# A change to a kernel

A Trainium2 kernel in raw Bass. Each change is traced through the code before it is run; then its result is given, and at the end why.

## The inputs

The reference program's inputs, by name, type and shape:

~~~text
x: float32 [128, 128, 2048]
cond_128: float32 [128, 128]
fside_S_0: float32 [128]
L0_cond_W0: float32 [128, 128]
L0_cond_b0: float32 [128]
L0_cond_W1: float32 [128, 128]
L0_cond_b1: float32 [128]
L0_cond_W2: float32 [128, 8]
L0_cond_b2: float32 [8]
L0_cond_weight: float32 [8, 128, 128, 1]
L0_cond_bias_k: float32 [8, 128]
L1_cond_weight: float32 [128, 32, 9]
L1_cond_c_weight: float32 [128, 128]
L2_cond_W0: float32 [128, 128]
L2_cond_b0: float32 [128]
L2_cond_W1: float32 [128, 128]
L2_cond_b1: float32 [128]
L2_cond_W2: float32 [128, 8]
L2_cond_b2: float32 [8]
L2_cond_weight: float32 [8, 128, 128, 1]
L2_cond_bias_k: float32 [8, 128]
L3_cond_weight: float32 [128, 32, 9]
L3_cond_c_weight: float32 [128, 128]
~~~

## The kernel

This version passes the check below. Parts that the changes do not touch are left out, as marked.

~~~python
import concourse.bass as bass
from concourse import mybir
from contextlib import ExitStack
def build_cond_resid(nc, x, small, mix_w, mix_b, conv_w, consts, scratch, out):
    fp32 = mybir.dt.float32
    f32r = mybir.dt.float32r
    ALU = mybir.AluOpType
    ACT = mybir.ActivationFunctionType
    AX_X = mybir.AxisListType.X
    B, C, T = x.shape
    PH = 4
    G = 4
    CG = C // G
    N = T // PH
    OFF = 3
    K = mix_b.shape[0]
    NL = 4
    HALO = N + 2
    SHIFTS = OFF * PH
    HIGH, LOW = 0, 1
    MIXES, CONVS = (0, 2), (1, 3)
    FIRST = 5 * 128 + 4 + 4 * K
    COLUMN, WIDTH = (0, 1, G + 1, G + 2), (1, G, 1, G)
    ctx = ExitStack()
    with ctx:
        def sb(name, shape, dt=fp32):
            return ctx.enter_context(nc.sbuf_tensor(name, shape, dt))
        def sem(name):
            return ctx.enter_context(nc.semaphore(name))
        x_t = sb("x_t", [128, G, N])
        xp = sb("xp", [128, 2, G, N], f32r)
        y1 = sb("y1", [128, 2, PH, HALO], f32r)
        y2 = sb("y2", [128, 2, G, N], f32r)
# ... lines 34 to 37 left out
        mix_sb = {l: sb(f"mix_sb{l}", [128, C, K + 1]) for l in MIXES}
        prod = {l: sb(f"prod{l}", [128, C, K + 1]) for l in MIXES}
        m_sum = {l: sb(f"m_sum{l}", [128, C]) for l in MIXES}
        m_own = {l: sb(f"m_own{l}", [128, 2, C], f32r) for l in MIXES}
        m_parts = {l: sb(f"m_parts{l}", [128, G, 2, C], f32r) for l in MIXES}
        bias = [sb(f"bias{l}", [128, WIDTH[l]]) for l in range(NL)]
        conv_raw = {l: sb(f"conv_raw{l}", [128, SHIFTS * 128]) for l in CONVS}
        conv_parts = {l: sb(f"conv_parts{l}", [128, 2, SHIFTS, 128], f32r) for l in CONVS}
        bias_table = sb("bias_table", [128, B, sum(WIDTH)])
        att_table = sb("att_table", [128, B, len(MIXES), K + 1])
        ps = ctx.enter_context(nc.psum_tensor("ps", [128, 8, N], fp32))
        consts_sb = sb("consts_sb", [128, 160])
        ident = consts_sb[:, 0:128]
        ident_g = consts_sb[:, 128:160]
        def flat(tile, pattern):
            return tile[:].rearrange(f"lane {pattern} -> lane ({pattern})")
        room = sb("room", [128, small.shape[1]])
# ... lines 55 to 65 left out
        emb_sb = part_of([128, B])
        mlp_w_sb = part_of([128, 4, 128])
        mlp_b_sb = part_of([128, 4])
        w2_sb = part_of([128, 2, K])
        b2_sb = part_of([128, 2, K])
        assert taken[0] == FIRST
        ctx_w_sb = part_of([128, 2, G, 128])
        side_sb = part_of([128, G])
        assert taken[0] == small.shape[1]
        mix_b_sb = sb("mix_b_sb", [K, 2, 128])
        hidden0 = sb("hidden0", [128, 2, B])
        hidden1 = sb("hidden1", [128, 2, B])
        att_sb = sb("att_sb", [128, 2, K])
        att_t = sb("att_t", [K, 2, B])
# ... lines 80 to 83 left out
        first_in, ctx_in, mix_b_in = sem("first_in"), sem("ctx_in"), sem("mix_b_in")
        mix_in = {l: sem(f"mix_in{l}") for l in MIXES}
        conv_in = {l: sem(f"conv_in{l}") for l in CONVS}
        hid0_mm, ctx_mm, hid1_mm = sem("hid0_mm"), sem("ctx_mm"), sem("hid1_mm")
        logit_mm, att_mm, att_t_mm, mix_b_mm = sem("logit_mm"), sem("att_mm"), sem("att_t_mm"), sem("mix_b_mm")
        hid0_set, hid1_set, expo_set = sem("hid0_set"), sem("hid1_set"), sem("expo_set")
        conv_high_set, mix_b_read = sem("conv_high_set"), sem("mix_b_read")
        table_act, table_dve = sem("table_act"), sem("table_dve")
        dve_chain = sem("dve_chain")
        logits_set, ctx_read, att_set = sem("logits_set"), sem("ctx_read"), sem("att_set")
        att_t_set = sem("att_t_set")
        conv_ident_set, conv_set = sem("conv_ident_set"), sem("conv_set")
        scaled = {l: sem(f"scaled{l}") for l in MIXES}
        summed = {l: sem(f"summed{l}") for l in MIXES}
        own_high = {l: sem(f"own_high{l}") for l in MIXES}
        own_set = {l: sem(f"own_set{l}") for l in MIXES}
        stored = {l: sem(f"stored{l}") for l in MIXES}
        spare_set, ones_set, zeros_set = sem("spare_set"), sem("ones_set"), sem("zeros_set")
        x_in = sem("x_in")
        m_in = {l: sem(f"m_in{l}") for l in (0, 2)}
        shuffled = [sem(f"shuffled{p}") for p in range(PH)]
        out_done = sem("out_done")
        mm = [sem(f"mm{l}") for l in range(NL)]
        x_high_set, x_low_set = sem("x_high_set"), sem("x_low_set")
# ... lines 108 to 113 left out
        def steps(step):
            for i in range(-1, 3):
                step(i, False)
# ... lines 117 to 119 left out
        def has(i, inner, lag):
            return inner or 0 <= i - lag < B
        def nth(j, k):
            return 4 * j + k + 1
        def is_last(i):
            return i - 2 == B - 1
        def by_phase(q):
            return ps[:, q, :].rearrange("c (m p) -> c p m", p=PH)
        def last_out(g, p):
            return flat(x_t, "g n")[CG * g:CG * (g + 1), :].rearrange("c (n p) -> c p n", p=PH)[:, p, :]
        def segment(part, q):
            return y1[:, part, :, 1 + q * (N // PH):1 + (q + 1) * (N // PH)]
        block = ctx.enter_context(nc.Block())
        @block.sync
        def _(sp):
            def load_x(j):
                for q in range(G):
                    sp.dma_start(x_t[CG * q:CG * (q + 1)],
                                 x[j].rearrange("(g c) (q n) -> q c g n", g=G, q=G)[q]).then_inc(x_in, 16)
            def store_matrix(layer, j):
                sp.wait_ge(own_set[layer], j + 1)
                sp.dma_start(scratch[layer // 2][bass.ds(j, 1)].rearrange("s c w o -> (s c) (w o)"),
                             flat(m_own[layer], "w o").bitcast(fp32)).then_inc(stored[layer], 16)
            def load_matrix(layer, j, first):
                if not first and layer == 0:
                    sp.wait_ge(mm[layer], 4 * j)
                sp.wait_ge(stored[layer], 16 * (j + 1))
                if not first and layer == 2:
                    sp.wait_ge(mm[layer], 4 * j)
                for q in range(G):
                    sp.dma_start(m_parts[layer][CG * q:CG * (q + 1)].rearrange("c g w o -> c g (w o)").bitcast(fp32),
                                 scratch[layer // 2][bass.ds(j, 1)].rearrange("s (g c) w o -> (s c) g (w o)", g=G)).then_inc(m_in[layer], 16)
            sp.dma_start(room[:, 0:FIRST], small[:, 0:FIRST]).then_inc(first_in, 16)
            sp.dma_start(consts_sb[:], consts).then_inc(first_in, 16)
            load_x(0)
            sp.dma_start(conv_raw[1][:], conv_w[0]).then_inc(conv_in[1], 16)
            sp.dma_start(mix_sb[0][:], mix_w[0]).then_inc(mix_in[0], 16)
            sp.dma_start(mix_b_sb[:], mix_b).then_inc(mix_b_in, 16)
            sp.dma_start(room[:, FIRST:], small[:, FIRST:]).then_inc(ctx_in, 16)
            sp.dma_start(mix_sb[2][:], mix_w[1]).then_inc(mix_in[2], 16)
            sp.dma_start(conv_raw[3][:], conv_w[1]).then_inc(conv_in[3], 16)
            store_matrix(0, 0)
            def step(i, inner):
                if has(i, inner, 1) and (inner or i > 1):
                    load_matrix(2, i - 1, False)
                if has(i, inner, -1):
                    load_matrix(0, i + 1, not inner and i == -1)
                if has(i, inner, 3):
                    sp.wait_ge(in_time_set, 4 * (i - 2))
                    sp.dma_start(out[i - 3], o_t[:]).then_inc(out_done, 16)
                if not inner and i == -1:
                    sp.wait_ge(x_low_set, 4)
                    load_x(1)
                if not inner and i == 0:
                    store_matrix(2, 0)
                    load_matrix(2, 0, True)
                if has(i, inner, -2):
                    store_matrix(0, i + 2)
                if has(i, inner, 2) and (inner or not is_last(i)):
                    for g in range(G // 2):
                        sp.wait_ge(phases_set, nth(i - 2, g))
                        for p in range(PH):
                            sp.dma_start(o_ch[CG * g:CG * (g + 1), p, :], o_ph[CG * p:CG * (p + 1), g, :]).then_inc(shuffled[p], 16)
                if has(i, inner, 0) and (inner or i != 0):
                    store_matrix(2, i)
                if has(i, inner, -2) and (inner or i != -1):
                    sp.wait_ge(x_low_set, 4 * (i + 2))
                    load_x(i + 2)
                if not inner and is_last(i):
                    for g in range(G):
                        sp.wait_ge(out_act, 2 * (g + 1))
                        sp.wait_ge(out_dve, 2 * (g + 1))
                        sp.dma_start(out[i - 2][CG * g:CG * (g + 1)],
                                     flat(x_t, "g n")[CG * g:CG * (g + 1)]).then_inc(out_done, 16)
            steps(step)
            with sp.Fori(3, B - 2) as i:
                step(i, True)
            last_steps(step)
            sp.wait_ge(out_done, 16 * (B - 1 + G))
        @block.tensor
        def _(pe):
            pe.wait_ge(first_in, 32)
            for l in range(2):
                nc.tensor.matmul(ps[:, l, 0:B], mlp_w_sb[:, 2 * l, :], emb_sb, start=True, stop=True).then_inc(hid0_mm, 1)
            for l in range(2):
                pe.wait_ge(hid0_set, l + 1)
                nc.tensor.matmul(ps[:, 2 + l, 0:B], mlp_w_sb[:, 2 * l + 1, :], hidden0[:, l, :], start=True, stop=True).then_inc(hid1_mm, 1)
            for l in range(2):
                pe.wait_ge(hid1_set, l + 1)
                nc.tensor.matmul(ps[:, 4 + l, 0:K], hidden1[:, l, :], w2_sb[:, l, :], start=True, stop=True).then_inc(logit_mm, 1)
            for l in range(2):
                pe.wait_ge(att_set, l + 1)
                for k in range(K):
                    last = nc.tensor.matmul(ps[:, 6 - 2 * l + k // 4, k % 4 * B:(k % 4 + 1) * B],
                                            att_sb[:, l, k:k + 1].broadcast_to([128, 128]), ident, start=True, stop=True)
                    if k % 4 == 3:
                        last.then_inc(att_mm, 1)
            for l in range(2):
                nc.tensor.matmul(ps[0:K, l, 0:B], att_sb[:, l, :], ident, start=True, stop=True).then_inc(att_t_mm, 1)
            def keep_busy(bank, times):
                for _ in range(times):
                    nc.tensor.matmul(ps[:, bank, :], xp[:, HIGH, 0, 0:128], xp[:, HIGH, 0, :], start=True, stop=True)
            pe.wait_ge(mix_b_in, 16)
            for l in range(2):
                pe.wait_ge(att_t_set, l + 1)
                nc.tensor.matmul(ps[:, 2 + l, 0:B], mix_b_sb[:, l, :], att_t[:, l, :], start=True, stop=True).then_inc(mix_b_mm, 1)
            pe.wait_ge(ctx_in, 16)
            pe.wait_ge(table_act, 1)
            pe.wait_ge(table_dve, 1)
            for l in range(2):
                for g in range(G):
                    last = nc.tensor.matmul(ps[:, 6 + l, g * B:(g + 1) * B], ctx_w_sb[:, l, g, :], emb_sb, start=True, stop=True)
                last.then_inc(ctx_mm, 1)
            pe.wait_ge(x_high_set, 1)
            keep_busy(0, 10)
            pe.wait_ge(mix_b_read, 2)
            PASSES = ((HIGH, HIGH), (HIGH, LOW), (LOW, HIGH))
            MIX, CONV = G * len(PASSES), SHIFTS * len(PASSES)
            ROUNDS = 2 * (MIX + CONV)
            LAG = 3
            def mix(layer, j, t, k, src, wait_src, wait_bank):
                rows = slice(CG * t, CG * (t + 1))
                g, n = divmod(k, len(PASSES))
                m, a = PASSES[n]
                if t == 0 and k == 0:
                    pe.wait_ge(m_in[layer], 16 * G * (j + 1))
                if t == 0 and n == 0:
                    pe.wait_ge(wait_src, nth(j, g))
                if k == 0:
                    wait_bank(t)
                ins = nc.tensor.matmul(ps[:, t, :], m_parts[layer][rows, g, m, :], src[rows, a, g, :],
                                       start=(k == 0), stop=(k == MIX - 1))
                if k == MIX - 1:
                    ins.then_inc(mm[layer], 1)
            def conv(layer, j, t, k, src, wait_src, wait_bank):
                rows = slice(CG * t, CG * (t + 1))
                s, n = divmod(k, len(PASSES))
                p_in, q = divmod(s, OFF)
                w, a = PASSES[n]
                if t == 0 and n == 0 and q == 0:
                    wait_src(p_in)
                if k == 0:
                    wait_bank(t)
                ins = nc.tensor.matmul(ps[:, 4 + t, :], conv_parts[layer][rows, w, PH * q + p_in, :], src[rows, a, p_in, q:q + N],
                                       start=(k == 0), stop=(k == CONV - 1))
                if k == CONV - 1:
                    ins.then_inc(mm[layer], 1)
            def tile_round(i, inner, t, r):
                now, last, before = has(i, inner, 0), has(i, inner, 1), has(i, inner, 2)
                def free0(q):
                    if inner or i >= 2:
                        pe.wait_ge(low_set[2], nth(i - 2, q))
                def free3(g):
                    if last:
                        pe.wait_ge(low_set[1], nth(i - 1, g))
                    elif before:
                        pe.wait_ge(phases_set, nth(i - 3, g))
                def free2(p):
                    if now:
                        pe.wait_ge(low_set[0], nth(i, p))
                    elif last:
                        pe.wait_ge(low_set[2], nth(i - 2, p))
                def free1(g):
                    if before:
                        pe.wait_ge(phases_set, nth(i - 2, g))
                    elif last:
                        pe.wait_ge(low_set[1], nth(i - 1, g))
                def ready3(p):
                    if p == 0 and not inner and i == 2:
                        pe.wait_ge(conv_set, 2)
                    pe.wait_ge(low_set[2], nth(i - 2, p))
                def ready1(p):
                    if p == 0:
                        if not inner and i == 0:
                            pe.wait_ge(zeros_set, 1)
                            pe.wait_ge(conv_set, 1)
                            pe.wait_ge(table_act, 2)
                            pe.wait_ge(table_dve, 2)
                            pe.wait_ge(ctx_read, 2)
                        pe.wait_ge(low_set[0], nth(i, G - 1))
                if r < MIX:
                    if now:
                        mix(0, i, t, r, xp, x_low_set, free0)
                elif r < MIX + CONV:
                    if before:
                        conv(3, i - 2, t, r - MIX, y3, ready3, free3)
                elif r < 2 * MIX + CONV:
                    if last:
                        mix(2, i - 1, t, r - MIX - CONV, y2, low_set[1], free2)
                elif now:
                    conv(1, i, t, r - 2 * MIX - CONV, y1, ready1, free1)
            def step(i, inner):
                if not inner and i == 0:
                    for r in range(MIX):
                        for t in range(G):
                            tile_round(0, False, t, r)
                for r in range(ROUNDS):
                    for t in range(G):
                        own = r - LAG * t
                        if not inner and i == 0 and own < MIX:
                            continue
                        if own >= 0:
                            tile_round(i, inner, t, own)
                        elif inner or i >= 0:
                            tile_round(i - 1, inner, t, own + ROUNDS)
# ... lines 325 to 329 left out
        def _(act):
            act.wait_ge(spare_set, 1)
            nc.scalar.activation(spare[:], spare[:], ACT.Gelu)
            act.wait_ge(first_in, 32)
            for l in range(2):
                act.wait_ge(hid0_mm, l + 1)
                nc.scalar.activation(hidden0[:, l, :], ps[:, l, 0:B], ACT.Gelu, bias=mlp_b_sb[:, 2 * l:2 * l + 1]).then_inc(hid0_set, 1)
            for l in range(2):
                act.wait_ge(hid1_mm, l + 1)
                nc.scalar.activation(hidden1[:, l, :], ps[:, 2 + l, 0:B], ACT.Gelu,
                                     bias=mlp_b_sb[:, 2 * l + 1:2 * l + 2]).then_inc(hid1_set, 1)
            for l in range(2):
                act.wait_ge(logits_set, l + 1)
                nc.scalar.activation(expo[:, l, :], logits[:, l, :], ACT.Exp, bias=neg_max[:, l:l + 1],
                                     accum_out=total[:, l:l + 1]).then_inc(expo_set, 1)
            def conv_high_part(layer):
                act.wait_ge(conv_ident_set, layer // 2 + 1)
                nc.scalar.copy(flat(conv_parts[layer], "w s m")[:, 0:SHIFTS * 128], conv_raw[layer][:]).then_inc(conv_high_set, 1)
            def att_rows(l):
                act.wait_ge(att_mm, 2 * l + 1)
                nc.scalar.copy(att_table[:, :, l, 0:4].rearrange("c j k -> c k j"),
                               ps[:, 6 - 2 * l, :].rearrange("c (k j) -> c k j", k=4)).then_inc(table_act, 1)
            def x_high(j, first):
                act.wait_ge(x_in, 16 * G * (j + 1))
                if not first:
                    act.wait_ge(mm[0], 4 * j)
                for g in range(G):
                    nc.scalar.copy(xp[:, HIGH, g, :], x_t[:, g, :]).then_inc(x_high_set, 1)
            att_rows(0)
            x_high(0, True)
            conv_high_part(1)
            att_rows(1)
            for l in range(2):
                act.wait_ge(mix_b_mm, l + 1)
                nc.scalar.copy(bias_table[:, :, COLUMN[2 * l]], ps[:, 2 + l, 0:B]).then_inc(mix_b_read, 1)
            for l in range(2):
                act.wait_ge(ctx_mm, l + 1)
                for g in range(G):
                    last = nc.scalar.activation(bias_table[:, :, COLUMN[2 * l + 1] + g], ps[:, 6 + l, g * B:(g + 1) * B],
                                                ACT.Identity, bias=side_sb[:, g:g + 1])
                last.then_inc(ctx_read, 1)
            def high(layer, j, k, dst, src, first):
                act.wait_ge(mm[layer], nth(j, k))
                if k == 0:
                    act.wait_ge(bias_set[layer], j + 1)
                    if not first:
                        act.wait_ge(mm[layer + 1], 4 * j)
                nc.scalar.activation(dst, src, ACT.Identity,
                                     bias=bias[layer][:, k % WIDTH[layer]:k % WIDTH[layer] + 1]).then_inc(high_set[layer], 1)
            def step(i, inner):
                now, last, before = has(i, inner, 0), has(i, inner, 1), has(i, inner, 2)
                if last:
                    for g in range(G):
                        high(1, i - 1, g, y2[:, HIGH, g, :], ps[:, 4 + g, :], not inner and i == 1)
                if now:
                    for q in range(G):
                        high(0, i, q, segment(HIGH, q), by_phase(q), not inner and i == 0)
                if now and has(i, inner, -1):
                    x_high(i + 1, False)
                if before:
                    final = not inner and is_last(i)
                    for g in range(G):
                        act.wait_ge(mm[3], nth(i - 2, g))
                        if g == 0:
                            act.wait_ge(bias_set[3], i - 1)
                            if final:
                                act.wait_ge(x_low_set, 4 * B)
                            elif inner or i > 2:
                                for p in range(PH):
                                    act.wait_ge(shuffled[p], 16 * G * (i - 2))
                        if final:
                            for p in range(2):
                                rows = slice(CG * p, CG * (p + 1))
                                nc.scalar.activation(last_out(g, p), ps[rows, 4 + g, :], ACT.Identity,
                                                     bias=bias[3][rows, g:g + 1]).then_inc(out_act, 1)
                        else:
                            nc.scalar.activation(o_ph[:, g, :], ps[:, 4 + g, :], ACT.Identity,
                                                 bias=bias[3][:, g:g + 1]).then_inc(phases_set, 1)
                if not inner and i == 0:
                    conv_high_part(3)
                if last:
                    for p in range(PH):
                        high(2, i - 1, p, y3[:, HIGH, p, 1:N + 1], ps[:, p, :], not inner and i == 1)
                if before and (inner or not is_last(i)):
                    act.wait_ge(phases_set, 4 * (i - 1))
                    if inner or i > 2:
                        act.wait_ge(in_time_set, 4 * (i - 2))
                    for g in range(G // 2, G):
                        for p in range(PH):
                            act.dma_start(o_ch[CG * g:CG * (g + 1), p, :], o_ph[CG * p:CG * (p + 1), g, :]).then_inc(shuffled[p], 16)
            steps(step)
            with act.Fori(3, B - 2) as i:
# ... lines 422 to 424 left out
        def _(dve):
            chained = [0]
            def chain(ins):
                chained[0] += 1
                ins.then_inc(dve_chain, 1)
                dve.wait_ge(dve_chain, chained[0])
            def conv_identity(layer):
                dve.wait_ge(conv_in[layer], 16)
                shifts = conv_raw[layer][:].rearrange("p (s m) -> p s m", s=SHIFTS)
                for p in range(PH):
                    own = shifts[:, PH + p, CG * p:CG * (p + 1)]
                    last = nc.vector.tensor_tensor(own, own, ident_g, ALU.add)
                last.then_inc(conv_ident_set, 1)
            def conv_low_part(layer):
                dve.wait_ge(conv_high_set, layer // 2 + 1)
                parts = flat(conv_parts[layer], "w s m")
                nc.vector.tensor_tensor(parts[:, SHIFTS * 128:], conv_raw[layer][:], parts[:, 0:SHIFTS * 128].bitcast(fp32),
                                        ALU.subtract).then_inc(conv_set, 1)
            def att_rows(l):
                dve.wait_ge(att_mm, 2 * l + 2)
                nc.vector.tensor_copy(att_table[:, :, l, 4:K].rearrange("c j k -> c k j"),
                                      ps[:, 7 - 2 * l, :].rearrange("c (k j) -> c k j", k=4)).then_inc(table_dve, 1)
            def matrix(layer, j, first):
                l = layer // 2
                if first:
                    dve.wait_ge(mix_in[layer], 16)
                    dve.wait_ge(ones_set, 1)
                    dve.wait_ge(table_act, l + 1)
                    dve.wait_ge(table_dve, l + 1)
                if not first:
                    dve.wait_ge(summed[layer], j)
                nc.vector.tensor_tensor(prod[layer][:], mix_sb[layer][:],
                                        att_table[:, bass.ds(j, 1), l, :].broadcast_to([128, C, K + 1]),
                                        ALU.mult).then_inc(scaled[layer], 1)
                dve.wait_ge(scaled[layer], j + 1)
                nc.vector.tensor_reduce(m_sum[layer][:], prod[layer][:], AX_X, ALU.add).then_inc(summed[layer], 1)
                dve.wait_ge(summed[layer], j + 1)
                if not first:
                    dve.wait_ge(stored[layer], 16 * j)
                nc.vector.tensor_copy(m_own[layer][:, HIGH], m_sum[layer][:]).then_inc(own_high[layer], 1)
                dve.wait_ge(own_high[layer], j + 1)
                nc.vector.tensor_tensor(m_own[layer][:, LOW], m_sum[layer][:], m_own[layer][:, HIGH].bitcast(fp32),
                                        ALU.subtract).then_inc(own_set[layer], 1)
            dve.wait_ge(first_in, 32)
            for l in range(2):
                dve.wait_ge(logit_mm, l + 1)
                chain(nc.vector.tensor_tensor(logits[:, l, :], ps[:, 4 + l, 0:K], b2_sb[:, l, :], ALU.add))
                chain(nc.vector.reduce_max(top[:, l:l + 1], logits[:, l, :], AX_X))
                nc.vector.tensor_scalar(neg_max[:, l:l + 1], top[:, l:l + 1], -1.0, None, ALU.mult).then_inc(logits_set, 1)
            for l in range(2):
                dve.wait_ge(expo_set, l + 1)
                chain(nc.vector.reciprocal(inv[:, l:l + 1], total[:, l:l + 1]))
                nc.vector.tensor_scalar(att_sb[:, l, :], expo[:, l, :], inv[:, l:l + 1], None, ALU.mult).then_inc(att_set, 1)
            att_rows(0)
            matrix(0, 0, True)
            for l in range(2):
                dve.wait_ge(att_t_mm, l + 1)
                nc.vector.tensor_copy(att_t[:, l, :], ps[0:K, l, 0:B]).then_inc(att_t_set, 1)
            conv_identity(1)
            att_rows(1)
            matrix(0, 1, False)
            conv_low_part(1)
            def low(layer, j, k, dst, src, high):
                dve.wait_ge(high_set[layer], nth(j, k))
                nc.vector.scalar_tensor_tensor(out=dst, in0=src, scalar=bias[layer][:, k % WIDTH[layer]:k % WIDTH[layer] + 1],
                                               in1=high.bitcast(fp32), op0=ALU.add, op1=ALU.subtract).then_inc(low_set[layer], 1)
            def step(i, inner):
                now, last = has(i, inner, 0), has(i, inner, 1)
                if last:
                    for g in range(G):
                        low(1, i - 1, g, y2[:, LOW, g, :], ps[:, 4 + g, :], y2[:, HIGH, g, :])
                if now:
                    for q in range(G):
                        low(0, i, q, segment(LOW, q), by_phase(q), segment(HIGH, q))
                if not inner and i == 0:
                    matrix(2, 0, True)
                if now and has(i, inner, -2):
                    matrix(0, i + 2, False)
                if now and (inner or i != 0):
                    matrix(2, i, False)
                if not inner and is_last(i):
                    dve.wait_ge(bias_set[3], B)
                    dve.wait_ge(x_low_set, 4 * B)
                    for g in range(G):
                        dve.wait_ge(mm[3], nth(i - 2, g))
                        for p in range(2, PH):
                            rows = slice(CG * p, CG * (p + 1))
                            nc.vector.tensor_scalar(last_out(g, p), ps[rows, 4 + g, :], bias[3][rows, g:g + 1], None,
                                                    ALU.add).then_inc(out_dve, 1)
                if last:
                    for p in range(PH):
                        low(2, i - 1, p, y3[:, LOW, p, 1:N + 1], ps[:, p, :], y3[:, HIGH, p, 1:N + 1])
# ... lines 517 to 520 left out
        @block.gpsimd
        def _(pool):
            nc.gpsimd.memset(spare[:], 0.0).then_inc(spare_set, 1)
            nc.gpsimd.memset(att_table[:, :, :, K:K + 1], 1.0).then_inc(ones_set, 1)
            for beside in (y1, y3):
                last = nc.gpsimd.memset(beside[:, :, :, 0:HALO:HALO - 1].bitcast(fp32), 0.0)
            last.then_inc(zeros_set, 1)
            def conv_identity(layer):
                pool.wait_ge(conv_in[layer], 16)
                shifts = conv_raw[layer][:].rearrange("p (s m) -> p s m", s=SHIFTS)
                for p in range(PH):
                    own = shifts[:, PH + p, CG * p:CG * (p + 1)]
                    last = nc.gpsimd.tensor_tensor(own, own, ident_g, ALU.add)
                last.then_inc(conv_ident_set, 1)
            def conv_low_part(layer):
                pool.wait_ge(conv_high_set, layer // 2 + 1)
                parts = flat(conv_parts[layer], "w s m")
                nc.gpsimd.tensor_tensor(parts[:, SHIFTS * 128:], conv_raw[layer][:], parts[:, 0:SHIFTS * 128].bitcast(fp32),
                                        ALU.subtract).then_inc(conv_set, 1)
            def set_bias(layer, j):
                nc.gpsimd.tensor_copy(bias[layer][:], bias_table[:, bass.ds(j, 1), COLUMN[layer]:COLUMN[layer] + WIDTH[layer]].rearrange("c j g -> c (j g)")).then_inc(bias_set[layer], 1)
            def x_low(j):
                for g in range(G):
                    pool.wait_ge(x_high_set, nth(j, g))
                    nc.gpsimd.tensor_tensor(xp[:, LOW, g, :], x_t[:, g, :], xp[:, HIGH, g, :].bitcast(fp32),
                                            ALU.subtract).then_inc(x_low_set, 1)
            def in_time(j):
                ov = o_t[:].rearrange("c (n p) -> c p n", p=PH)
                for p in range(PH):
                    nc.gpsimd.tensor_copy(ov[:, p, :], o_ch[:, p, :]).then_inc(in_time_set, 1)
            def step(i, inner):
                now, last, before = has(i, inner, 0), has(i, inner, 1), has(i, inner, 2)
                if now and last:
                    pool.wait_ge(low_set[1], 4 * i)
                    set_bias(1, i)
                if now and (inner or i + 1 < B):
                    pool.wait_ge(low_set[0], 4 * (i + 1))
                    set_bias(0, i + 1)
                if now and has(i, inner, -1):
                    x_low(i + 1)
                if not inner and i == 0:
                    conv_low_part(3)
                if before and (inner or i - 1 < B):
                    pool.wait_ge(phases_set, 4 * (i - 1))
                    set_bias(3, i - 1)
                if before and (inner or not is_last(i)):
                    if inner or i > 2:
                        pool.wait_ge(out_done, 16 * (i - 2))
                    for p in range(PH):
                        pool.wait_ge(shuffled[p], 16 * G * (i - 1))
                if last and (inner or i < B):
                    pool.wait_ge(low_set[2], 4 * i)
                    set_bias(2, i)
                if before and (inner or not is_last(i)):
                    in_time(i - 2)
            pool.wait_ge(first_in, 32)
            x_low(0)
            pool.wait_ge(mix_b_read, 2)
            pool.wait_ge(ctx_read, 2)
            for layer in range(NL):
                set_bias(layer, 0)
            conv_identity(3)
            steps(step)
            with pool.Fori(3, B - 2) as i:
                step(i, True)
            last_steps(step)
def kernel(x, cond_128, fside_S_0, **weights):
# ... lines 588 to 593 left out
    B, C, T = x.shape
    K = w["L0_cond_bias_k"].shape[0]
    G, PH, SHIFTS = 4, 4, 12
    CG = C // G
    TAPS = w["L1_cond_weight"].shape[2]
    def by_phases(a):
        a = a.reshape(*a.shape[:-1], G, 1, CG)
        return np.broadcast_to(a, (*a.shape[:-2], PH, CG)).reshape(*a.shape[:-2], PH * CG)
# ... lines 602 to 612 left out
    def mixing(a):
        return np.concatenate([a[..., 0].transpose(2, 1, 0), np.eye(C, dtype=a.dtype)[:, :, None]], axis=2)
# ... lines 615 to 633 left out
    aps = {name: nc.dram_tensor(name, a.shape, mybir.dt.from_np(a.dtype), kind="ExternalInput").ap()
           for name, a in arrays.items()}
    scratch = nc.dram_tensor("mixed", (2, B, C, 2, C), mybir.dt.float32, kind="Internal").ap()
    out = nc.dram_tensor("out", (B, C, T), mybir.dt.float32, kind="ExternalOutput").ap()
# ... lines 638 to 641 left out
~~~

## The check

Each version is built for the chip and then run in the instruction-level simulator with its race detector on. The run must end, and the outputs must be finite and agree with the reference within bounds. A version can fail by a data race, a semaphore race, a deadlock, NaN or inf, wrong values, a read of memory that it has not written, or a refusal by the build. The simulator fills memory that was never written with NaN and refuses most reads of bytes that still belong to an earlier tile. The race detector takes semaphore waits and drains, with what follows from them, as order. Queue order serves between TensorE's matmuls and transposes, except in the row-tile case below; on another engine it does not order a compute instruction's write after an earlier compute instruction's read, whatever the distance. It also counts as data races, when nothing orders them, two engines on one PSUM bank and 32-partition quadrant, reads included; two matmuls from different row tiles of one tiling mode into one bank and quadrant; and two Pool instructions in which different Q7 cores both read or both write the same 16 partitions, the cores being counted from each operand's start partition. A wait on an engine's compute instruction covers its earlier compute instructions. Most reads of SBUF or PSUM bytes last written under another tensor's name are refused, padding included.

## Change 1, to the kernel above

~~~diff
--- before.py
+++ after.py
@@ -45,6 +45,8 @@
         conv_parts = {l: sb(f"conv_parts{l}", [128, 2, SHIFTS, 128], f32r) for l in CONVS}
         bias_table = sb("bias_table", [128, B, sum(WIDTH)])
         att_table = sb("att_table", [128, B, len(MIXES), K + 1])
+        att_first = sb("att_first", [128, len(MIXES), K + 1])
+        spread = sb("spread", [128, 128], f32r)
         ps = ctx.enter_context(nc.psum_tensor("ps", [128, 8, N], fp32))
         consts_sb = sb("consts_sb", [128, 160])
         ident = consts_sb[:, 0:128]
@@ -98,6 +100,10 @@
         own_high = {l: sem(f"own_high{l}") for l in MIXES}
         own_set = {l: sem(f"own_set{l}") for l in MIXES}
         stored = {l: sem(f"stored{l}") for l in MIXES}
+        att_first_mm, att_first_set = sem("att_first_mm"), sem("att_first_set")
+        spread_set, spread_mm = sem("spread_set"), sem("spread_mm")
+        spread_act, spread_dve = sem("spread_act"), sem("spread_dve")
+        filler_set = sem("filler_set")
         spare_set, ones_set, zeros_set = sem("spare_set"), sem("ones_set"), sem("zeros_set")
         x_in = sem("x_in")
         m_in = {l: sem(f"m_in{l}") for l in (0, 2)}
@@ -151,10 +157,10 @@
                                  scratch[layer // 2][bass.ds(j, 1)].rearrange("s (g c) w o -> (s c) g (w o)", g=G)).then_inc(m_in[layer], 16)
             sp.dma_start(room[:, 0:FIRST], small[:, 0:FIRST]).then_inc(first_in, 16)
             sp.dma_start(consts_sb[:], consts).then_inc(first_in, 16)
+            sp.dma_start(mix_b_sb[:], mix_b).then_inc(mix_b_in, 16)
+            sp.dma_start(mix_sb[0][:], mix_w[0]).then_inc(mix_in[0], 16)
             load_x(0)
             sp.dma_start(conv_raw[1][:], conv_w[0]).then_inc(conv_in[1], 16)
-            sp.dma_start(mix_sb[0][:], mix_w[0]).then_inc(mix_in[0], 16)
-            sp.dma_start(mix_b_sb[:], mix_b).then_inc(mix_b_in, 16)
             sp.dma_start(room[:, FIRST:], small[:, FIRST:]).then_inc(ctx_in, 16)
             sp.dma_start(mix_sb[2][:], mix_w[1]).then_inc(mix_in[2], 16)
             sp.dma_start(conv_raw[3][:], conv_w[1]).then_inc(conv_in[3], 16)
@@ -162,8 +168,10 @@
             def step(i, inner):
                 if has(i, inner, 1) and (inner or i > 1):
                     load_matrix(2, i - 1, False)
-                if has(i, inner, -1):
-                    load_matrix(0, i + 1, not inner and i == -1)
+                if not inner and i in (0, 1):
+                    store_matrix(0, i + 1)
+                if has(i, inner, 0) and has(i, inner, -1):
+                    load_matrix(0, i + 1, False)
                 if has(i, inner, 3):
                     sp.wait_ge(in_time_set, 4 * (i - 2))
                     sp.dma_start(out[i - 3], o_t[:]).then_inc(out_done, 16)
@@ -173,7 +181,7 @@
                 if not inner and i == 0:
                     store_matrix(2, 0)
                     load_matrix(2, 0, True)
-                if has(i, inner, -2):
+                if has(i, inner, -2) and (inner or i > 0):
                     store_matrix(0, i + 2)
                 if has(i, inner, 2) and (inner or not is_last(i)):
                     for g in range(G // 2):
@@ -198,51 +206,73 @@
             sp.wait_ge(out_done, 16 * (B - 1 + G))
         @block.tensor
         def _(pe):
-            pe.wait_ge(first_in, 32)
-            for l in range(2):
-                nc.tensor.matmul(ps[:, l, 0:B], mlp_w_sb[:, 2 * l, :], emb_sb, start=True, stop=True).then_inc(hid0_mm, 1)
-            for l in range(2):
-                pe.wait_ge(hid0_set, l + 1)
-                nc.tensor.matmul(ps[:, 2 + l, 0:B], mlp_w_sb[:, 2 * l + 1, :], hidden0[:, l, :], start=True, stop=True).then_inc(hid1_mm, 1)
-            for l in range(2):
-                pe.wait_ge(hid1_set, l + 1)
-                nc.tensor.matmul(ps[:, 4 + l, 0:K], hidden1[:, l, :], w2_sb[:, l, :], start=True, stop=True).then_inc(logit_mm, 1)
-            for l in range(2):
-                pe.wait_ge(att_set, l + 1)
+            def keep_busy(times):
+                for _ in range(times):
+                    nc.tensor.matmul(ps[:, 7, :], y2[:, HIGH, 0, 0:128], y2[:, HIGH, 0, :], start=True, stop=True)
+            def att_to_all(l):
                 for k in range(K):
                     last = nc.tensor.matmul(ps[:, 6 - 2 * l + k // 4, k % 4 * B:(k % 4 + 1) * B],
                                             att_sb[:, l, k:k + 1].broadcast_to([128, 128]), ident, start=True, stop=True)
                     if k % 4 == 3:
                         last.then_inc(att_mm, 1)
+            pe.wait_ge(filler_set, 1)
+            keep_busy(7)
+            pe.wait_ge(first_in, 32)
+            for l in range(2):
+                nc.tensor.matmul(ps[:, l, 0:B], mlp_w_sb[:, 2 * l, :], emb_sb, start=True, stop=True).then_inc(hid0_mm, 1)
+            keep_busy(1)
+            for l in range(2):
+                pe.wait_ge(hid0_set, l + 1)
+                nc.tensor.matmul(ps[:, 2 + l, 0:B], mlp_w_sb[:, 2 * l + 1, :], hidden0[:, l, :], start=True, stop=True).then_inc(hid1_mm, 1)
+            keep_busy(1)
+            for l in range(2):
+                pe.wait_ge(hid1_set, l + 1)
+                nc.tensor.matmul(ps[:, 4 + l, 0:K], hidden1[:, l, :], w2_sb[:, l, :], start=True, stop=True).then_inc(logit_mm, 1)
+            keep_busy(3)
+            for l in range(2):
+                pe.wait_ge(att_set, l + 1)
+                nc.tensor.matmul(ps[:, 2 + l, 0:K], ident[:, 0:1].broadcast_to([128, 128]), att_sb[:, l, :],
+                                 start=True, stop=True).then_inc(att_first_mm, 1)
             for l in range(2):
                 nc.tensor.matmul(ps[0:K, l, 0:B], att_sb[:, l, :], ident, start=True, stop=True).then_inc(att_t_mm, 1)
-            def keep_busy(bank, times):
-                for _ in range(times):
-                    nc.tensor.matmul(ps[:, bank, :], xp[:, HIGH, 0, 0:128], xp[:, HIGH, 0, :], start=True, stop=True)
+            att_to_all(0)
             pe.wait_ge(mix_b_in, 16)
             for l in range(2):
                 pe.wait_ge(att_t_set, l + 1)
-                nc.tensor.matmul(ps[:, 2 + l, 0:B], mix_b_sb[:, l, :], att_t[:, l, :], start=True, stop=True).then_inc(mix_b_mm, 1)
-            pe.wait_ge(ctx_in, 16)
-            pe.wait_ge(table_act, 1)
-            pe.wait_ge(table_dve, 1)
-            for l in range(2):
-                for g in range(G):
-                    last = nc.tensor.matmul(ps[:, 6 + l, g * B:(g + 1) * B], ctx_w_sb[:, l, g, :], emb_sb, start=True, stop=True)
-                last.then_inc(ctx_mm, 1)
-            pe.wait_ge(x_high_set, 1)
-            keep_busy(0, 10)
+                pe.wait_ge(att_first_set, l + 1)
+                nc.tensor.matmul(ps[:, 2 + l, B:2 * B], mix_b_sb[:, l, :], att_t[:, l, :], start=True, stop=True).then_inc(mix_b_mm, 1)
+            att_to_all(1)
             pe.wait_ge(mix_b_read, 2)
+            pe.wait_ge(spread_set, 1)
+            pe.wait_ge(own_set[0], 1)
+            for g in range(G):
+                rows = slice(CG * g, CG * (g + 1))
+                nc.tensor.matmul(ps[:, g, N // 2:], spread[rows, :], flat(m_own[0], "w o")[rows, :],
+                                 start=True, stop=True).then_inc(spread_mm, 1)
+            def side_bias():
+                pe.wait_ge(ctx_in, 16)
+                pe.wait_ge(table_act, 1)
+                pe.wait_ge(table_dve, 1)
+                for l in range(2):
+                    for g in range(G):
+                        last = nc.tensor.matmul(ps[:, 6 + l, g * B:(g + 1) * B], ctx_w_sb[:, l, g, :], emb_sb, start=True, stop=True)
+                    last.then_inc(ctx_mm, 1)
             PASSES = ((HIGH, HIGH), (HIGH, LOW), (LOW, HIGH))
             MIX, CONV = G * len(PASSES), SHIFTS * len(PASSES)
             ROUNDS = 2 * (MIX + CONV)
             LAG = 3
-            def mix(layer, j, t, k, src, wait_src, wait_bank):
+            def mix(layer, j, t, k, src, wait_src, wait_bank, first=False):
                 rows = slice(CG * t, CG * (t + 1))
                 g, n = divmod(k, len(PASSES))
                 m, a = PASSES[n]
                 if t == 0 and k == 0:
-                    pe.wait_ge(m_in[layer], 16 * G * (j + 1))
+                    if layer == 2:
+                        pe.wait_ge(m_in[layer], 16 * G * (j + 1))
+                    elif first:
+                        pe.wait_ge(spread_act, 1)
+                        pe.wait_ge(spread_dve, 1)
+                    else:
+                        pe.wait_ge(m_in[layer], 16 * G * j)
                 if t == 0 and n == 0:
                     pe.wait_ge(wait_src, nth(j, g))
                 if k == 0:
@@ -284,6 +314,10 @@
                         pe.wait_ge(phases_set, nth(i - 2, g))
                     elif last:
                         pe.wait_ge(low_set[1], nth(i - 1, g))
+                    elif g < 2:
+                        pe.wait_ge(table_act, 2 + g)
+                    else:
+                        pe.wait_ge(ctx_read, g - 1)
                 def ready3(p):
                     if p == 0 and not inner and i == 2:
                         pe.wait_ge(conv_set, 2)
@@ -293,13 +327,10 @@
                         if not inner and i == 0:
                             pe.wait_ge(zeros_set, 1)
                             pe.wait_ge(conv_set, 1)
-                            pe.wait_ge(table_act, 2)
-                            pe.wait_ge(table_dve, 2)
-                            pe.wait_ge(ctx_read, 2)
                         pe.wait_ge(low_set[0], nth(i, G - 1))
                 if r < MIX:
                     if now:
-                        mix(0, i, t, r, xp, x_low_set, free0)
+                        mix(0, i, t, r, xp, x_low_set, free0, not inner and i == 0)
                 elif r < MIX + CONV:
                     if before:
                         conv(3, i - 2, t, r - MIX, y3, ready3, free3)
@@ -313,6 +344,7 @@
                     for r in range(MIX):
                         for t in range(G):
                             tile_round(0, False, t, r)
+                    side_bias()
                 for r in range(ROUNDS):
                     for t in range(G):
                         own = r - LAG * t
@@ -345,29 +377,35 @@
             def conv_high_part(layer):
                 act.wait_ge(conv_ident_set, layer // 2 + 1)
                 nc.scalar.copy(flat(conv_parts[layer], "w s m")[:, 0:SHIFTS * 128], conv_raw[layer][:]).then_inc(conv_high_set, 1)
-            def att_rows(l):
-                act.wait_ge(att_mm, 2 * l + 1)
-                nc.scalar.copy(att_table[:, :, l, 0:4].rearrange("c j k -> c k j"),
-                               ps[:, 6 - 2 * l, :].rearrange("c (k j) -> c k j", k=4)).then_inc(table_act, 1)
+            def att_rows(bank, l, half):
+                act.wait_ge(att_mm, 2 * l + half + 1)
+                nc.scalar.copy(att_table[:, :, l, 4 * half:4 * half + 4].rearrange("c j k -> c k j"),
+                               ps[:, bank, :].rearrange("c (k j) -> c k j", k=4)).then_inc(table_act, 1)
             def x_high(j, first):
                 act.wait_ge(x_in, 16 * G * (j + 1))
                 if not first:
                     act.wait_ge(mm[0], 4 * j)
                 for g in range(G):
                     nc.scalar.copy(xp[:, HIGH, g, :], x_t[:, g, :]).then_inc(x_high_set, 1)
-            att_rows(0)
+            def side_bias():
+                for l in range(2):
+                    act.wait_ge(ctx_mm, l + 1)
+                    for g in range(G):
+                        last = nc.scalar.activation(bias_table[:, :, COLUMN[2 * l + 1] + g], ps[:, 6 + l, g * B:(g + 1) * B],
+                                                    ACT.Identity, bias=side_sb[:, g:g + 1])
+                    last.then_inc(ctx_read, 1)
+            for l in range(2):
+                act.wait_ge(att_t_mm, l + 1)
+                nc.scalar.copy(att_t[:, l, :], ps[0:K, l, 0:B]).then_inc(att_t_set, 1)
+            att_rows(6, 0, 0)
+            for l in range(2):
+                act.wait_ge(mix_b_mm, l + 1)
+                nc.scalar.copy(bias_table[:, :, COLUMN[2 * l]], ps[:, 2 + l, B:2 * B]).then_inc(mix_b_read, 1)
             x_high(0, True)
+            act.wait_ge(spread_mm, 2)
+            nc.scalar.copy(m_parts[0][:, 0:2].rearrange("c g w o -> c g (w o)"), ps[:, 0:2, N // 2:]).then_inc(spread_act, 1)
             conv_high_part(1)
-            att_rows(1)
-            for l in range(2):
-                act.wait_ge(mix_b_mm, l + 1)
-                nc.scalar.copy(bias_table[:, :, COLUMN[2 * l]], ps[:, 2 + l, 0:B]).then_inc(mix_b_read, 1)
-            for l in range(2):
-                act.wait_ge(ctx_mm, l + 1)
-                for g in range(G):
-                    last = nc.scalar.activation(bias_table[:, :, COLUMN[2 * l + 1] + g], ps[:, 6 + l, g * B:(g + 1) * B],
-                                                ACT.Identity, bias=side_sb[:, g:g + 1])
-                last.then_inc(ctx_read, 1)
+            att_rows(4, 1, 0)
             def high(layer, j, k, dst, src, first):
                 act.wait_ge(mm[layer], nth(j, k))
                 if k == 0:
@@ -384,6 +422,9 @@
                 if now:
                     for q in range(G):
                         high(0, i, q, segment(HIGH, q), by_phase(q), not inner and i == 0)
+                if not inner and i == 0:
+                    att_rows(5, 1, 1)
+                    side_bias()
                 if now and has(i, inner, -1):
                     x_high(i + 1, False)
                 if before:
@@ -428,44 +469,45 @@
                 chained[0] += 1
                 ins.then_inc(dve_chain, 1)
                 dve.wait_ge(dve_chain, chained[0])
-            def conv_identity(layer):
-                dve.wait_ge(conv_in[layer], 16)
-                shifts = conv_raw[layer][:].rearrange("p (s m) -> p s m", s=SHIFTS)
-                for p in range(PH):
-                    own = shifts[:, PH + p, CG * p:CG * (p + 1)]
-                    last = nc.vector.tensor_tensor(own, own, ident_g, ALU.add)
-                last.then_inc(conv_ident_set, 1)
             def conv_low_part(layer):
                 dve.wait_ge(conv_high_set, layer // 2 + 1)
                 parts = flat(conv_parts[layer], "w s m")
                 nc.vector.tensor_tensor(parts[:, SHIFTS * 128:], conv_raw[layer][:], parts[:, 0:SHIFTS * 128].bitcast(fp32),
                                         ALU.subtract).then_inc(conv_set, 1)
-            def att_rows(l):
-                dve.wait_ge(att_mm, 2 * l + 2)
-                nc.vector.tensor_copy(att_table[:, :, l, 4:K].rearrange("c j k -> c k j"),
-                                      ps[:, 7 - 2 * l, :].rearrange("c (k j) -> c k j", k=4)).then_inc(table_dve, 1)
-            def matrix(layer, j, first):
+            def att_rows(bank, l, half):
+                dve.wait_ge(att_mm, 2 * l + half + 1)
+                nc.vector.tensor_copy(att_table[:, :, l, 4 * half:4 * half + 4].rearrange("c j k -> c k j"),
+                                      ps[:, bank, :].rearrange("c (k j) -> c k j", k=4)).then_inc(table_dve, 1)
+            def att_of_first(l):
+                dve.wait_ge(att_first_mm, l + 1)
+                nc.vector.tensor_copy(att_first[:, l, 0:K], ps[:, 2 + l, 0:K]).then_inc(att_first_set, 1)
+            def matrix(layer, j, first=False, second=False):
                 l = layer // 2
                 if first:
                     dve.wait_ge(mix_in[layer], 16)
                     dve.wait_ge(ones_set, 1)
-                    dve.wait_ge(table_act, l + 1)
-                    dve.wait_ge(table_dve, l + 1)
-                if not first:
+                    dve.wait_ge(att_first_set, l + 1)
+                    att = att_first[:, l:l + 1, :]
+                else:
                     dve.wait_ge(summed[layer], j)
-                nc.vector.tensor_tensor(prod[layer][:], mix_sb[layer][:],
-                                        att_table[:, bass.ds(j, 1), l, :].broadcast_to([128, C, K + 1]),
+                    att = att_table[:, bass.ds(j, 1), l, :]
+                nc.vector.tensor_tensor(prod[layer][:], mix_sb[layer][:], att.broadcast_to([128, C, K + 1]),
                                         ALU.mult).then_inc(scaled[layer], 1)
                 dve.wait_ge(scaled[layer], j + 1)
                 nc.vector.tensor_reduce(m_sum[layer][:], prod[layer][:], AX_X, ALU.add).then_inc(summed[layer], 1)
                 dve.wait_ge(summed[layer], j + 1)
+                if layer == 0 and second:
+                    dve.wait_ge(spread_mm, G)
                 if not first:
                     dve.wait_ge(stored[layer], 16 * j)
                 nc.vector.tensor_copy(m_own[layer][:, HIGH], m_sum[layer][:]).then_inc(own_high[layer], 1)
                 dve.wait_ge(own_high[layer], j + 1)
                 nc.vector.tensor_tensor(m_own[layer][:, LOW], m_sum[layer][:], m_own[layer][:, HIGH].bitcast(fp32),
                                         ALU.subtract).then_inc(own_set[layer], 1)
+            nc.vector.memset(y2[:, HIGH, 0, :].bitcast(fp32), 0.0).then_inc(filler_set, 1)
             dve.wait_ge(first_in, 32)
+            nc.vector.tensor_copy(spread[:].rearrange("c (t o) -> c t o", t=G),
+                                  ident_g.rearrange("c (t o) -> c t o", t=1).broadcast_to([128, G, CG])).then_inc(spread_set, 1)
             for l in range(2):
                 dve.wait_ge(logit_mm, l + 1)
                 chain(nc.vector.tensor_tensor(logits[:, l, :], ps[:, 4 + l, 0:K], b2_sb[:, l, :], ALU.add))
@@ -475,14 +517,17 @@
                 dve.wait_ge(expo_set, l + 1)
                 chain(nc.vector.reciprocal(inv[:, l:l + 1], total[:, l:l + 1]))
                 nc.vector.tensor_scalar(att_sb[:, l, :], expo[:, l, :], inv[:, l:l + 1], None, ALU.mult).then_inc(att_set, 1)
-            att_rows(0)
-            matrix(0, 0, True)
-            for l in range(2):
-                dve.wait_ge(att_t_mm, l + 1)
-                nc.vector.tensor_copy(att_t[:, l, :], ps[0:K, l, 0:B]).then_inc(att_t_set, 1)
-            conv_identity(1)
-            att_rows(1)
-            matrix(0, 1, False)
+            for l in range(2):
+                att_of_first(l)
+            matrix(0, 0, first=True)
+            for g in range(G):
+                if g == 1:
+                    dve.wait_ge(spread_mm, G)
+                    nc.vector.tensor_copy(m_parts[0][:, 2:4].rearrange("c g w o -> c g (w o)"), ps[:, 2:4, N // 2:]).then_inc(spread_dve, 1)
+                dve.wait_ge(x_high_set, g + 1)
+                nc.vector.tensor_tensor(xp[:, LOW, g, :], x_t[:, g, :], xp[:, HIGH, g, :].bitcast(fp32),
+                                        ALU.subtract).then_inc(x_low_set, 1)
+            att_rows(7, 0, 1)
             conv_low_part(1)
             def low(layer, j, k, dst, src, high):
                 dve.wait_ge(high_set[layer], nth(j, k))
@@ -497,11 +542,17 @@
                     for q in range(G):
                         low(0, i, q, segment(LOW, q), by_phase(q), segment(HIGH, q))
                 if not inner and i == 0:
-                    matrix(2, 0, True)
-                if now and has(i, inner, -2):
-                    matrix(0, i + 2, False)
+                    dve.wait_ge(table_act, 1)
+                    dve.wait_ge(table_dve, 1)
+                    matrix(0, 1, second=True)
+                    matrix(2, 0, first=True)
+                if not inner and i == 1:
+                    matrix(0, 2)
+                    dve.wait_ge(table_act, 3)
+                if now and has(i, inner, -2) and (inner or i != 0):
+                    matrix(0, i + 2)
                 if now and (inner or i != 0):
-                    matrix(2, i, False)
+                    matrix(2, i)
                 if not inner and is_last(i):
                     dve.wait_ge(bias_set[3], B)
                     dve.wait_ge(x_low_set, 4 * B)
@@ -521,6 +572,7 @@
         @block.gpsimd
         def _(pool):
             nc.gpsimd.memset(spare[:], 0.0).then_inc(spare_set, 1)
+            nc.gpsimd.memset(att_first[:, :, K:K + 1], 1.0)
             nc.gpsimd.memset(att_table[:, :, :, K:K + 1], 1.0).then_inc(ones_set, 1)
             for beside in (y1, y3):
                 last = nc.gpsimd.memset(beside[:, :, :, 0:HALO:HALO - 1].bitcast(fp32), 0.0)
@@ -574,12 +626,14 @@
                 if before and (inner or not is_last(i)):
                     in_time(i - 2)
             pool.wait_ge(first_in, 32)
-            x_low(0)
+            conv_identity(1)
             pool.wait_ge(mix_b_read, 2)
-            pool.wait_ge(ctx_read, 2)
-            for layer in range(NL):
+            for layer in MIXES:
                 set_bias(layer, 0)
             conv_identity(3)
+            pool.wait_ge(ctx_read, 2)
+            for layer in CONVS:
+                set_bias(layer, 0)
             steps(step)
             with pool.Fori(3, B - 2) as i:
                 step(i, True)
~~~

### Trace

1. Hunks in order.
 - New SBUF: `att_first` (72 B per partition) and `spread` (512 B, f32r). Seven new semaphores.
 - SP: `mix_b` and `mix_w[0]` loads move up. The load of layer 0, j=0 is dropped. Stores of layer 0, j=1 and 2 move to the start of steps 0 and 1.
 - PE preamble: `keep_busy` on y2 into bank 7. `att_first` goes to banks 2/3, mix_b to columns B:2B of 2/3, and `spread` products to columns N//2: of banks 0 to 3. `side_bias` follows the first mix. `m_in[0]` thresholds shift by one load.
 - `free1` takes new waits for i=0; `ready1` loses three.
 - ACT takes att_t and banks 6, 4, 5, half of m_parts, and a late `side_bias`.
 - DVE takes the filler memset, spread, att_first, x_low of j=0, the other half of m_parts and bank 7. Matrix (0,1) moves into step 0.
 - Pool takes `conv_identity(1)` and sets the conv biases after `ctx_read`.

2. Shapes. `scratch` (2, B, C, 2, C) is stored from 128 partitions, so C=128, CG=32. `att_sb` by `ident` fills 0:B, so B=128. The four-way bank split gives N=512 and K=8. Does N//2 fit a matrix? `flat(m_own[0], "w o")` is 256 wide and N//2: is 256 columns: exact. The 584 added bytes are small, and the formed tensors sum to about 187 KiB. The skill's SBUF page leaves about 208 KiB usable; `part_of` and lines 34 to 37 are partly unseen, but they predate the change.

3. Does the spread product give the matrix the scratch trip gave? `spread` repeats `ident_g` four times, so row c holds a one at every t*32 + c mod 32. This assumes `ident_g` is a stacked 32-identity, as `conv_identity` already uses it. For g, output partition 32t+c becomes `m_own[32g+c, :]`. The old load put `(g c)` at partition c of each q, block g, which is identical. Both operands are f32r and the values are already rounded to f32r, so multiplying by one loses nothing.

4. Banks 0 to 3 before the spread products. Banks 0/1 held att_t, read by ACT; PE waits `att_t_set` 2 before the second mix_b. Banks 2/3 held att_first, read by DVE; PE waits `att_first_set, l + 1`, then writes B:2B; ACT reads that, and `pe.wait_ge(mix_b_read, 2)` follows. Among the spread products row tile g alone writes bank g, so no two of their row tiles share a bank.
 After: ACT waits `spread_mm` 2 and reads banks 0/1 while PE may still write 2/3; DVE waits G for 2/3. The first mix waits `spread_act` and `spread_dve` before any tile. Mix tile t writes bank t from the same row tile as spread g=t.

5. Who writes `att_first` before matrix(0,0) reads it? Columns 0:K come from DVE, waited by `att_first_set, l + 1`. Column K comes from Pool's memset, issued before the `ones_set` memset, and a wait on an engine's compute instruction covers its earlier compute instructions. The product with `ident[:, 0:1]` broadcast picks row 0 of att_sb on all 128 partitions, which is j=0. Bank 2+l was last read by ACT for hidden1, behind `hid1_set`.

6. Filler. y2[:, HIGH, 0, :] is zeroed by DVE and PE waits `filler_set` 1. Bank 7 has no other reader until DVE's `att_rows(7, 0, 1)`, which follows att_mm 2, later on PE. ACT's first y2 write waits `mm[1]`, after all those reads, and PE's wait puts the memset before it.

7. Table counts. `att_mm` rises 1, 2 for banks 6, 7 and 3, 4 for banks 4, 5; each `att_rows` waits 2l+half+1: 1, 2, 3, 4. `table_act` reaches 3 (banks 6, 4, 5), `table_dve` 1. Is any old threshold of table_dve 2 left? No: `ready1` loses it and side_bias asks 1. Matrix (0,1) waits 1 and 1; matrix (2,1) in step 1 follows `table_act, 3`. Matrix (2,0) uses att_first.
 First conv into banks 4 to 7: bank 4 waits table_act 2, bank 5 waits 3, bank 6 ctx_read 1, bank 7 ctx_read 2. Side bias itself waits for both readers of banks 6 and 7. Every reader is covered, though the waits now sit in `free1`.

8. Deadlock in the start-up? ACT's `high(0, 0)` needs `bias_set[0]`. Pool sets it after mix_b_read and before `pool.wait_ge(ctx_read, 2)`. ACT's side_bias then feeds that wait; PE issued its matmuls right after the first mix, and their table waits precede step 0 on ACT and DVE. DVE's `spread_mm` wait needs own_set[0] 1 (earlier on DVE), mix_b_read and spread_set. ACT's x_high precedes its own spread wait, so DVE's `x_high_set` 1 arrives. `conv_identity(1)` on Pool needs only conv_in and first_in, so conv_high and conv_low follow. The chain has no cycle.

9. SP by hand.
 - Start: store (0,0), reaching stored 16. Step -1: load_x(1) after x_low 4.
 - Step 0: store (0,1) awaits own_set 2; DVE makes it after low(0,0), with `spread_mm, G` and stored 16 guarding m_own. Load (0,1) waits mm[0] 4 and stored 32; mix j=1 waits m_in 64. Then store and load (2,0), then load_x(2).
 - Step 1: store (0,2), which DVE makes after low(0,1). Load (0,2) waits mm[0] 8. Store (0,3): DVE waits stored 48, already issued.
 - Step 2 and the loop: load i+1 then store i+2, so mix j waits 64j, matching j loads. The final load is j=B-1 by `has(i, inner, -1)`; `last_steps` is unseen.

10. Semaphores with two writers. `x_low_set` gets four from DVE, then Pool. Pool's j=1 waits x_high 5 and up, behind x_in 128, which SP issues only after x_low 4; PE's waits 1 to 4 precede mm[0] 4. So only DVE can meet them. `conv_set`: Pool's increment for layer 3 follows low_set[0] 4, after DVE's conv_low_part(1), so wait 1 stays DVE's.

11. Same-engine hazards. DVE rewrites prod after `summed`, and m_sum after the newer `scaled` wait, which covers the earlier m_own reader. The Pool conv_identity instructions write different columns from partition 0, so each core keeps its partitions. side_bias writes bias_table columns 1 to 4 and 6 to 9, while early set_bias reads 0 and 5. The overwrite of m_parts[0] at j=1 is behind mm[0] 4, and the overwrite of xp LOW by Pool behind x_high(1), which waited the same.

12. Operand legality. ACT and DVE read PSUM across two banks in one access pattern. The skill's advanced page says trn2 allows reading multiple banks with one instruction. Every DVE instruction added has at most one PSUM input, and Pool gets none. The new PE operands are fp32 with fp32 or f32r with f32r.

13. Weighing. No fault remains. The riskiest access is the first mix reading m_parts[0] written by two engines from banks 0 to 3, closed by `pe.wait_ge(spread_act, 1)` and `pe.wait_ge(spread_dve, 1)`. The version is forecast to pass, with residual doubt about the omitted lines.

Verdict before the run: it passes the check (chance of passing: 87 in 100).

### Result

The version passed the check. It also gave the right result on a Trainium2 chip.

## Why change 1 passed

A near version failed with a data race:

~~~text
PsumBankConflict: PSUM bank conflict (core 0): PE WRITE(ps) and the earlier DVE READ(ps) both use PSUM bank 2, partitions 0-31, and nothing orders them: the earlier instruction is DVE instruction #13 and engine PE is only synchronized with DVE instructions through #12.
Prior Instruction I-3386 : DVE TensorCopy wait:S[att_first_mm]>=1 out=[dt.float32@att_first_set:[[18, 128], [1, 8]]] in=[dt.float32@ps_set+1024:[[4096, 128], [1, 8]]]  update:S[att_first_set]++1
[cut]
~~~

From that version to this one:

~~~diff
--- before.py
+++ after.py
@@ -240,6 +240,8 @@
             for l in range(2):
                 pe.wait_ge(att_t_set, l + 1)
+                pe.wait_ge(att_first_set, l + 1)
                 nc.tensor.matmul(ps[:, 2 + l, B:2 * B], mix_b_sb[:, l, :], att_t[:, l, :], start=True, stop=True).then_inc(mix_b_mm, 1)
             att_to_all(1)
+            pe.wait_ge(mix_b_read, 2)
             pe.wait_ge(spread_set, 1)
             pe.wait_ge(own_set[0], 1)
@@ -256,5 +258,4 @@
                         last = nc.tensor.matmul(ps[:, 6 + l, g * B:(g + 1) * B], ctx_w_sb[:, l, g, :], emb_sb, start=True, stop=True)
                     last.then_inc(ctx_mm, 1)
-            pe.wait_ge(mix_b_read, 2)
             PASSES = ((HIGH, HIGH), (HIGH, LOW), (LOW, HIGH))
             MIX, CONV = G * len(PASSES), SHIFTS * len(PASSES)
~~~

The place that could most easily have broken is PSUM bank 2. `att_of_first(0)` reads `ps[:, 2 + l, 0:K]` on DVE, and the first bias matmul then writes `ps[:, 2 + l, B:2 * B]`. The columns are disjoint but the bank is the same. The message and the skill's PSUM page both treat that as a conflict per bank and quadrant, whatever the columns.

`pe.wait_ge(att_first_set, l + 1)` orders the pair. `att_t_set` cannot: ACT increments it after reading banks 0 and 1, and the printed code gives ACT no wait on DVE's copy.

The near version lacked that line. Its message names DVE instruction #13. Counting the memset, the `spread` copy, six logit instructions and four for `att_sb` gives 12, so #13 is `att_of_first(0)`. PE "is only synchronized with DVE instructions through #12", which matches `att_set` at 2. The DVE side is named outright; the PE instruction is cut, but PE's later writes to bank 2 follow its wait on `own_set[0]`, which DVE sets after that copy, so only the mix_b matmul fits.

The same hunk puts `mix_b_read` before the `spread` matmuls, whose outputs share banks 2 and 3 with ACT's reads. No printed message shows that pair; a failure from it alone is not run. The passing kernel before the change had no `att_first` reader in these banks.

The trace in hindsight. Step 4 decided it: "PE waits `att_first_set, l + 1`, then writes B:2B", followed by `mix_b_read` before the `spread` products. Those are the ordering lines the near version had missing or too late.



Recounts agree: 584 added bytes, seven semaphores, `table_act` reaching 3, `m_in` 64 for j=1, `x_in` 128. Step 2 rested on omitted tensors for its 187 KiB, step 3 on the unseen contents of `ident_g`, step 9 on `last_steps`. The result settles these for the shapes run, and the chip run separately shows the right output there.

To carry over: when a new result is put in unused columns of a PSUM bank, check that the writing engine's waits cover every earlier reader of that bank; a wait on a semaphore raised by an engine other than the reader's covers a reader only if that engine was itself ordered after the reader, by its waits or what follows from them, before the increment.
